# A change to a kernel

A Trainium2 kernel in raw Bass. Each change is traced through the code before it is run; then its result is given, and at the end why.

## The inputs

The reference program's inputs, by name, type and shape:

~~~text
L0_attn_x: float32 [8, 512, 128]
L0_attn_Wq: float32 [128, 128]
L0_attn_bq: float32 [128]
L0_attn_Wk: float32 [128, 128]
L0_attn_bk: float32 [128]
L0_attn_Wv: float32 [128, 128]
L0_attn_bv: float32 [128]
L0_ffn_gate_w: float32 [8, 128]
L0_ffn_experts_gate_up: float32 [8, 352, 128]
L0_ffn_experts_down: float32 [8, 128, 176]
L0_ffn_shared_gate_w: float32 [352, 128]
L0_ffn_shared_up_w: float32 [352, 128]
L0_ffn_shared_down_w: float32 [128, 352]
L0_ffn_shared_expert_gate_w: float32 [1, 128]
~~~

## The kernel

This version passes the check below. Parts that the changes do not touch are left out, as marked.

~~~python
from contextlib import ExitStack
import concourse.bass as bass
from concourse import mybir
F32 = mybir.dt.float32
F32R = mybir.dt.float32r
BF16 = mybir.dt.bfloat16
U32 = mybir.dt.uint32
I32 = mybir.dt.int32
ALU = mybir.AluOpType
ACT = mybir.ActivationFunctionType
AX = mybir.AxisListType
P = 128
B, S, D = 8, 512, 128
TJ = S // P
E, I, SI = 8, 176, 352
K_TOP = 2
R = E + 1
VG = D + R + 1
QKV = 2 * D + VG
SCALE = 1.0 / float(D) ** 0.5
EPS = 1e-5
ST = 3
SROWS = [P, P, SI - 2 * P]
SIZES = (4, 4)
G = len(SIZES)
FIRST = [sum(SIZES[:g]) for g in range(G + 1)]
GB = max(SIZES)
GT = GB * TJ
PAIRS = [-(-(K_TOP * n * TJ + E - 1) // 2) for n in SIZES]
# ... lines 30 to 34 left out
YR = 4
HALF = I + 16
HW = 2 * HALF
WE = 4 * D
BIG = 16384.0
RING = 8
XG_RING = 8
YEV = 4
DX = D + 1
HIDR = 4
# ... lines 45 to 58 stand in the diff
        for b in range(FIRST[g], FIRST[g + 1]):
            rows += of("PV0 PV1 PR SX", b)
        rows += of("RA CN RC RB RD", g)
# ... lines 62 to 82 stand in the diff
    steps = []
    for run in ORDER.split():
        n = int(run[1:])
        steps += left[run[0]][:n]
        del left[run[0]][:n]
# ... lines 88 to 94 stand in the diff
    holder = [None] * ACC
    banks, before = {}, {}
    def take(use, bank):
        banks.setdefault(use, []).append(bank)
        before.setdefault(use, []).append(holder[bank])
        holder[bank] = (*use, len(banks[use]) - 1)
    for use in STEPS:
        if use == ("B", -1):
# ... lines 103 to 114 left out
def moe_attention_layer(nc, x, front, consts, block_no, result_rows, blank, w_su, w_sd, w_ru, w_rd, out):
    x_v = x.rearrange("b (p j) d -> b p (j d)", j=TJ)
    out_v = out.rearrange("b (p j) d -> b p (j d)", j=TJ)
    rows = [nc.dram_tensor(f"rows{g}", (2 * PAIRS[g] * P, DX), F32, kind="Internal").ap() for g in range(G)]
    res = [nc.dram_tensor(f"res{g}", (K_TOP * GB * S + SLOTS, D), F32, kind="Internal").ap() for g in range(G)]
    with ExitStack() as ctx:
        def sb(name, shape, dt=F32):
            return ctx.enter_context(nc.sbuf_tensor(name, shape, dt))
        def pb(name, shape):
            return ctx.enter_context(nc.psum_tensor(name, shape, F32))
        def sem(name):
            return ctx.enter_context(nc.semaphore(name))
        frt = sb("frt", [P, FRONT])
# ... lines 128 to 135 stand in the diff
        blkno = sb("blkno", [1, NBLK])
        dest = sb("dest", [P, K_TOP, GT], I32)
        before = sb("before", [P, P], BF16)
# ... lines 139 to 145 stand in the diff
        wr_hi_f, wr_lo_f = (w[:].rearrange("p e n -> p (e n)") for w in (wr_hi, wr_lo))
        wrd = sb("wrd", [P, E * WE])
# ... lines 148 to 155 stand in the diff
        hid = sb("hid", [P, HIDR, S])
# ... lines 157 to 162 stand in the diff
        at = XG_RING * 2 * DX
        gsil = late[:, at:at + 4 * I].rearrange("p (r k i) -> p r k i", r=2, k=2)
        at += 4 * I
        yev = late[:, at:at + YEV * 2 * D].rearrange("p (r k d) -> p r k d", r=YEV, k=2)
        su_raw = probs[:].rearrange("p j s -> p (j s)")[:, 0:2 * SI]
        yrow = xn[:].rearrange("p b j d -> p (b j d)")[:, 0:B * S].rearrange("p (r w s) -> p r w s", w=2, s=S)
        stats = sb("stats", [P, TJ, 6])
        mv = sb("mv", [P, B, TJ, 2])
        veps = sb("veps", [P, B, TJ])
# ... lines 172 to 180 stand in the diff
        cmp = scr[:, 0:E * KMAX].rearrange("p (e k) -> p e k", e=E)
        is_b = scr[:, 0:GT * E].rearrange("p (t e) -> p t e", t=GT)
        ebc = scr[0:1, E * KMAX:E * KMAX + NBLK * E].rearrange("p (n e) -> p n e", n=NBLK)
        rank = sb("rank", [P, B, TJ, E])
# ... lines 185 to 206 left out
        s_x = [sem(f"x_loaded{b}") for b in range(B)]
        s_front, s_cst, s_su, s_sd, s_rd, s_store = map(
            sem, ["front_loaded", "consts_loaded", "shared_up_loaded", "shared_down_loaded", "routed_down_loaded", "stored"])
        s_ru = [sem("routed_up_loaded0"), sem("routed_up_loaded1")]
        s_xg = [sem(f"rows_loaded{i}") for i in range(XG_RING)]
        s_oz = [sem(f"results_sent{r}") for r in range(YEV)]
        s_dest, s_dloaded = sem("result_rows_set"), sem("result_rows_loaded")
        s_clear = [sem(f"slots_cleared{g}") for g in range(G)]
# ... lines 215 to 230 stand in the diff
            sem, ["gate_made", "up_made", "silu_made", "hid_made", "down_tile"])
        s_cs, s_c1, s_out = map(sem, ["shared_added", "first_added", "summed"])
        s_neg, s_grow, s_share = map(sem, ["shared_logit_kept", "shared_exp", "share_step"])
        s_rx, s_rxhi, s_rxlo, s_rgu, s_rsilu, s_rh = map(
            sem, ["rows_turned", "rows_hi", "rows_lo", "blocks_gate_up", "blocks_silu", "blocks_hid"])
        s_rth, s_rhk, s_rdn, s_yev = map(sem, ["blocks_turned", "blocks_hid_kept", "blocks_down", "results_kept"])
        def tile(b, j):
            return slice(j * P, (j + 1) * P)
        def bank(kind, n, k=0):
            return ps[:, BANKS[kind, n][k]]
# ... lines 241 to 256 left out
        def _(sp):
            def clear_rows(g):
                sp.dma_start(rows[g].rearrange("(p n) d -> p (n d)", p=P), blank[:, 0:2 * PAIRS[g] * DX]).then_inc(s_clear[g], 16)
            sp.dma_start(xs[:, 0], x_v[0]).then_inc(s_x[0], 16)
            sp.dma_start(frt[:], front).then_inc(s_front, 16)
            sp.dma_start(dest[:], result_rows).then_inc(s_dloaded, 16)
            for b in range(1, 4):
                sp.dma_start(xs[:, b], x_v[b]).then_inc(s_x[b], 16)
# ... lines 265 to 269 left out
            for b in range(4, 6):
                sp.dma_start(xs[:, b], x_v[b]).then_inc(s_x[b], 16)
# ... lines 272 to 288 left out
            def load_results(b):
# ... lines 290 to 297 left out
                for w in range(K_TOP):
                    at = (w * GB + lb) * S
                    src = res[g][at:at + S].rearrange("(p j) d -> p (j d)", p=P)
                    sp.dma_start(yrow[:, b % YR, w], src).then_inc(s_back[b], 16)
            for kind, n in STEPS:
# ... lines 303 to 310 left out
                if kind == "C":
                    sp.wait_ge(s_out, n + 1)
                    sp.dma_start(out_v[n], xs[:, n]).then_inc(s_store, 16)
            sp.wait_ge(s_store, 16 * B)
        @block.gpsimd
        def _(pool):
# ... lines 317 to 319 left out
            def inverse_deviation(b):
                pool.wait_ge(s_ve, b + 1)
                if b == 0:
                    pool.wait_ge(s_set, 2)
                nc.gpsimd.tensor_tensor(rstd[:, b], veps[:, b], mhalf[:], ALU.pow).then_inc(s_rstd, 1)
# ... lines 325 to 334 stand in the diff
            def scatter(g, half, w):
                b0, b1 = halves(g)[half]
# ... lines 337 to 349 left out
            def send_results(p):
# ... lines 351 to 353 left out
                for k in range(2):
                    nc.gpsimd.indirect_dma_start(
                        out=res[g], out_offset=bass.IndirectOffsetOnAxis(ap=xg[:, p % XG_RING, k, D:DX].bitcast(U32), axis=0),
# ... lines 357 to 361 left out
            for kind, n in STEPS:
                if kind == "M":
# ... lines 364 to 371 stand in the diff
                    send_results(n)
        @block.scalar
# ... lines 374 to 381 stand in the diff
            def routed_hi(part):
                act.wait_ge(s_ru[part], 16)
                es = slice(part * E // 2, (part + 1) * E // 2)
                nc.scalar.activation(wr_hi[:, es, 0:2 * I], ru_raw[:, es], ACT.Copy).then_inc(s_wrhi, 1)
            def normalise(b):
                act.wait_ge(s_nmr, b + 1)
                for j in range(TJ):
                    nc.scalar.activation(xn[:, b, j, 0:D], xs[:, b, tile(b, j)], ACT.Identity,
                                         bias=nmr[:, b, j:j + 1], scale=rstd[:, b, j:j + 1]).then_inc(s_xn, 1)
            def rows_hi(b):
                r = b % RING
                act.wait_ge(s_xt, b + 1)
# ... lines 394 to 407 stand in the diff
            def gated(b, t):
                M, n = SROWS[t], ST * b + t
                act.wait_ge(s_g, n + 1)
                if n:
# ... lines 412 to 421 stand in the diff
                if b:
# ... lines 423 to 436 stand in the diff
            def block_rows_hi(p):
                if p:
# ... lines 439 to 441 left out
                nc.scalar.activation(xgT_hi[:, p % 2].rearrange("p (k d) -> p k d", k=2), gur[:, :, 2 * I:2 * I + P],
                                     ACT.Copy).then_inc(s_rxhi, 1)
# ... lines 444 to 448 left out
            def keep_results(p):
                act.wait_ge(s_rdn, p + 1)
                if p >= YEV:
                    results_sent(act, p - YEV)
# ... lines 453 to 458 stand in the diff
                    shared_hi()
                if kind in ("W2", "W3"):
                    routed_hi(int(kind[1]) - 2)
                if kind == "N":
# ... lines 463 to 476 stand in the diff
                    gated(n, int(kind[1]))
                if kind in ("E0", "E1", "E2", "E3"):
                    exponentials(n, int(kind[1]))
                if kind in ("T0", "T1", "T2", "T3"):
                    keep_turned(n, int(kind[1]))
                if kind == "B":
# ... lines 483 to 489 left out
        def _(dve):
            def moments(b):
                dve.wait_ge(s_x[b], 16)
                for j in range(TJ):
                    ins = nc.vector.bn_stats(stats[:, j], xs[:, b, tile(b, j)])
                ins.then_inc(s_st, 1)
                dve.wait_ge(s_st, b + 1)
                for j in range(TJ):
                    ins = nc.vector.bn_aggr(mv[:, b, j], stats[:, j])
                ins.then_inc(s_mv, 1)
                dve.wait_ge(s_mv, b + 1)
                nc.vector.tensor_scalar(veps[:, b], mv[:, b, :, 1], EPS, None, ALU.add).then_inc(s_ve, 1)
            def shift(b):
                dve.wait_ge(s_rstd, b + 1)
# ... lines 504 to 538 stand in the diff
                dve.wait_ge(s_share, 2 * b + 1)
                nc.vector.reciprocal(share[:, b], share[:, b]).then_inc(s_share, 1)
            def chosen(g):
# ... lines 542 to 544 left out
                dve.wait_ge(s_rk, RK * FIRST[g + 1])
                nc.vector.tensor_scalar(selb[:, 0:SIZES[g] * TJ], rank[:, FIRST[g]:FIRST[g + 1]].rearrange("p b j e -> p (b j) e"), float(K_TOP), None,
                                        ALU.is_lt).then_inc(s_rt, 1)
            def slots(g):
# ... lines 549 to 556 left out
                nc.vector.tensor_reduce(nblk[:], cmp, AX.X, ALU.add).then_inc(s_rt, 1)
                step(3)
                nc.vector.tensor_tensor(upto[:], nblk[:].unsqueeze(1).broadcast_to([P, E, E]),
                                        upto_e.rearrange("p (a c) -> p a c", a=E), ALU.mult).then_inc(s_rt, 1)
                step(4)
                nc.vector.tensor_reduce(last[:], upto[:], AX.X, ALU.add).then_inc(s_rt, 1)
                step(5)
                nc.vector.tensor_tensor(base[:], last[:], nblk[:], ALU.subtract).then_inc(s_rt, 1)
                step(6)
                nc.vector.scalar_tensor_tensor(out=slot[:, 0:gt], in0=base[:].unsqueeze(1).broadcast_to([P, gt, E]), scalar=float(P),
                                               in1=bank("CN", g)[:, 0:gt * E].rearrange("p (t e) -> p t e", e=E),
                                               op0=ALU.mult, op1=ALU.add).then_inc(s_rt, 1)
                step(7)
                nc.vector.scalar_tensor_tensor(out=m_a[:, 0:gt], in0=selb[:, 0:gt], scalar=-BIG, in1=slot[:, 0:gt],
                                               op0=ALU.mult, op1=ALU.add).then_inc(s_rt, 1)
                nc.vector.scalar_tensor_tensor(out=m_b[:, 0:gt], in0=selb[:, 0:gt], scalar=BIG, in1=slot[:, 0:gt],
                                               op0=ALU.mult, op1=ALU.add).then_inc(s_rt, 1)
                step(8)
                nc.vector.tensor_reduce(x_a[:, 0:gt], m_a[:, 0:gt], AX.X, ALU.min).then_inc(s_rt, 1)
                step(9)
                nc.vector.tensor_reduce(x_b[:, 0:gt], m_b[:, 0:gt], AX.X, ALU.max).then_inc(s_rt, 1)
                ts = slice(FIRST[g] * TJ, FIRST[g + 1] * TJ)
                step(10)
                nc.vector.tensor_scalar(idx[:, 0, ts], x_a[:, 0:gt], BIG, None, ALU.add).then_inc(s_rt, 1)
                step(11)
                nc.vector.tensor_scalar(idx[:, 1, ts], x_b[:, 0:gt], -BIG, None, ALU.add).then_inc(s_rt, 1)
                nc.vector.tensor_tensor(ebc[:, 0:nb], blkno[:, 0:nb].unsqueeze(2).broadcast_to([1, nb, E]),
                                        last[0:1].unsqueeze(1).broadcast_to([1, nb, E]), ALU.is_ge).then_inc(s_rt, 1)
                step(14)
                nc.vector.tensor_reduce(ebs[:, 0:nb], ebc[:, 0:nb], AX.X, ALU.add).then_inc(s_rt, 1)
                step(15)
                nc.vector.tensor_scalar(ebase[:, 2 * FIRST_PAIR[g]:2 * FIRST_PAIR[g + 1]], ebs[:, 0:nb], float(E - 1), float(WE), ALU.min, ALU.mult).then_inc(s_rt, 1)
            def logits_below_max(g):
                gt = SIZES[g] * TJ
                lg = logit[:, FIRST[g]:FIRST[g + 1]].rearrange("p b j r -> p (b j) r")
                nc.vector.tensor_reduce(lmax[:, 0:gt], lg[:, :, 0:E], AX.X, ALU.max).then_inc(s_rt, 1)
                dve.wait_ge(s_rt, g * RT + 17)
                nc.vector.tensor_tensor(ein[:, 0:gt], lg[:, :, 0:E], lmax[:, 0:gt].unsqueeze(2).broadcast_to([P, gt, E]),
                                        ALU.subtract).then_inc(s_rt, 1)
            def weights(g):
# ... lines 597 to 599 left out
                nc.vector.tensor_tensor(is_a[:, 0:gt], m_a[:, 0:gt], x_a[:, 0:gt].unsqueeze(2).broadcast_to([P, gt, E]), ALU.is_equal).then_inc(s_rt, 1)
                nc.vector.tensor_tensor(is_b[:, 0:gt], m_b[:, 0:gt], x_b[:, 0:gt].unsqueeze(2).broadcast_to([P, gt, E]), ALU.is_equal).then_inc(s_rt, 1)
                dve.wait_ge(s_gexp, g + 1)
                nc.vector.tensor_reduce(den[:, 0:gt], eout[:, 0:gt], AX.X, ALU.add).then_inc(s_rt, 1)
                step(19)
                nc.vector.tensor_tensor(is_a[:, 0:gt], is_a[:, 0:gt], eout[:, 0:gt], ALU.mult).then_inc(s_rt, 1)
                step(20)
                nc.vector.tensor_tensor(is_b[:, 0:gt], is_b[:, 0:gt], eout[:, 0:gt], ALU.mult).then_inc(s_rt, 1)
                step(22)
                nc.vector.tensor_reduce(e_a[:, 0:gt], is_a[:, 0:gt], AX.X, ALU.add).then_inc(s_rt, 1)
                step(23)
                nc.vector.tensor_reduce(e_b[:, 0:gt], is_b[:, 0:gt], AX.X, ALU.add).then_inc(s_rt, 1)
# ... lines 612 to 615 left out
                nc.vector.tensor_tensor(w_a[:, ts], e_a[:, 0:gt], rden[:, 0:gt], ALU.mult).then_inc(s_rt, 1)
                nc.vector.tensor_tensor(w_b[:, ts], e_b[:, 0:gt], rden[:, 0:gt], ALU.mult).then_inc(s_rt, 1)
            def routed_lo(part):
                dve.wait_ge(s_wrhi, part + 1)
                es = slice(part * E // 2, (part + 1) * E // 2)
                nc.vector.tensor_tensor(wr_lo[:, es, 0:2 * I], ru_raw[:, es], wr_hi[:, es, 0:2 * I].bitcast(F32), ALU.subtract).then_inc(s_wrlo, 1)
            def product(b, t):
                M, n = SROWS[t], ST * b + t
# ... lines 624 to 626 left out
                    dve.wait_ge(s_dnt, n - HIDR + 1)
                nc.vector.tensor_tensor(hid[0:M, n % HIDR], silu[0:M], bank(f"G{t}", b, 1)[0:M], ALU.mult).then_inc(s_prod, 1)
# ... lines 629 to 637 stand in the diff
                                                         in1=xs[:, b, tile(b, j)], op0=ALU.mult, op1=ALU.add)
                ins.then_inc(s_cs, 1)
            def add_attention(b):
                dve.wait_ge(s_av, b + 1)
                dve.wait_ge(s_cs, b + 1)
                dve.wait_ge(s_pinv, b + 1)
                for j in range(TJ):
                    ins = nc.vector.scalar_tensor_tensor(out=xs[:, b, tile(b, j)], in0=bank("AV", b)[:, tile(b, j)], scalar=pinv[:, b % 2, j:j + 1],
                                                         in1=xs[:, b, tile(b, j)], op0=ALU.mult, op1=ALU.add)
                ins.then_inc(s_ca, 1)
            def add_routed(b):
# ... lines 649 to 651 left out
                for w, (w_of, done) in enumerate(((w_a, s_c1), (w_b, s_out))):
                    if w:
                        dve.wait_ge(s_c1, b + 1)
                    for j in range(TJ):
                        n = b * TJ + j
                        ins = nc.vector.scalar_tensor_tensor(out=xs[:, b, tile(b, j)], in0=yrow[:, b % YR, w, tile(b, j)],
                                                             scalar=w_of[:, n:n + 1], in1=xs[:, b, tile(b, j)],
                                                             op0=ALU.mult, op1=ALU.add)
                    ins.then_inc(done, 1)
            def sums_inverted(b):
                dve.wait_ge(s_exp, (b + 1) * TJ)
                nc.vector.reciprocal(pinv[:, b % 2], psums[:]).then_inc(s_pinv, 1)
            def block_product(p):
# ... lines 665 to 671 left out
                nc.vector.tensor_tensor(hb[:, p % 2].rearrange("p (k i) -> p k i", k=2)[:, :, 0:I], gsil[:, p % 2],
                                        gur[:, :, I:2 * I], ALU.mult).then_inc(s_rh, 1)
            def block_rows_lo(p):
                dve.wait_ge(s_rxhi, p + 1)
                nc.vector.tensor_tensor(xgT_lo[:, p % 2].rearrange("p (k d) -> p k d", k=2), gur[:, :, 2 * I:2 * I + P],
                                        xgT_hi[:, p % 2].bitcast(F32).rearrange("p (k d) -> p k d", k=2),
                                        ALU.subtract).then_inc(s_rxlo, 1)
            def keep_block_hidden(p):
                dve.wait_ge(s_rth, p + 1)
                if p:
# ... lines 682 to 687 stand in the diff
                    routed_lo(int(kind[1]) - 2)
                if kind == "M":
                    moments(n)
                if kind == "N":
                    shift(n)
# ... lines 693 to 699 stand in the diff
                    shares(n)
                if kind == "RA":
# ... lines 702 to 728 left out
        def _(pe):
            def three(out_ap, w_hi, w_lo, m_hi, m_lo, start=True, stop=True):
                nc.tensor.matmul(out_ap, w_lo, m_hi, start=start, stop=False, skip_group_check=True)
                nc.tensor.matmul(out_ap, w_hi, m_hi, start=False, stop=False, skip_group_check=True)
                return nc.tensor.matmul(out_ap, w_hi, m_lo, start=False, stop=stop, skip_group_check=True)
            def left(use):
                kind, n, k = use
                j = int(kind[-1]) if kind[-1].isdigit() else 0
                if kind == "O":
# ... lines 738 to 744 stand in the diff
                use = BEFORE[kind, n][k]
                if use:
                    pe.wait_ge(*left(use))
            def turn_rows(b):
                wait_bank("PX", b)
                for j in range(TJ):
                    pe.wait_ge(s_xn, b * TJ + j + 1)
                    ins = nc.tensor.transpose(bank("PX", b)[:, tile(b, j)], xn[:, b, j, 0:D], ident)
                ins.then_inc(s_xt, 1)
# ... lines 754 to 766 stand in the diff
                    pe.wait_ge(s_tri, 1)
                pe.wait_ge(s_rt, g * RT + 1)
                wait_bank("CN", g)
                counts, gt = bank("CN", g), SIZES[g] * TJ
                chosen = selb[:].rearrange("p t e -> p (t e)")
                nc.tensor.matmul(counts[:, 0:gt * E], before[:], chosen[:, 0:gt * E], start=True, stop=False, skip_group_check=True)
                for s in range(1, gt + 1):
                    ins = nc.tensor.matmul(counts[:, s * E:(gt + 1) * E], ones[:, 0:P], chosen[:, 0:(gt + 1 - s) * E],
                                           start=False, stop=(s == gt), skip_group_check=True)
                ins.then_inc(s_cnt, 1)
            def gate_up(b, t):
                M, n, r = SROWS[t], ST * b + t, b % RING
                if n == 0:
                    pe.wait_ge(s_sulo, 1)
                if t == 0:
                    pe.wait_ge(s_xlo, b + 1)
                for which, ready in ((0, s_g), (1, s_u)):
                    wait_bank(f"G{t}", b, which)
                    cols = slice(which * SI + t * P, which * SI + t * P + M)
                    three(bank(f"G{t}", b, which)[0:M], su_hi[:, cols], su_lo[:, cols], xT_hi[:, r], xT_lo[:, r]).then_inc(ready, 1)
            def down(b, t):
                M, n = SROWS[t], ST * b + t
# ... lines 789 to 793 left out
                for j in range(TJ):
                    ins = nc.tensor.matmul(acc[:, tile(b, j)], hid[0:M, n % HIDR, tile(b, j)], sd[0:M, t * D:(t + 1) * D],
# ... lines 796 to 831 stand in the diff
            def places_of_experts(p):
                g, lp = group_of(p)
                if lp == 0:
                    pe.wait_ge(s_rt, g * RT + 16)
                at = [pe.alloc_register(f"place{2 * p + i}") for i in range(2 * AHEAD)]
                pe.reg_load(at, ebase[0:1, 2 * p:2 * (p + AHEAD)])
                for i, reg in enumerate(at):
                    places[2 * p + i] = pe.snap(reg, donate=True, min_val=0, max_val=(E - 1) * WE)
            def turn_block_rows(p):
# ... lines 841 to 843 left out
                if p == 0:
                    for k in range(2):
                        wait_bank("B", -1, k)
# ... lines 847 to 850 left out
                for k in range(2):
                    ins = nc.tensor.transpose(gur[:, k, 2 * I:2 * I + P], xg[:, p % XG_RING, k, 0:D], ident)
                ins.then_inc(s_rx, 1)
            def blocks_gate_up(p):
# ... lines 855 to 859 left out
                for k in range(2):
                    up = bass.ds(places[2 * p + k], 2 * I)
                    o, at = gur[:, k, 0:2 * I], slice(k * P, (k + 1) * P)
                    ins = three(o, xgT_hi[:, p % 2, at], xgT_lo[:, p % 2, at], wr_hi_f[:, up], wr_lo_f[:, up])
                ins.then_inc(s_rgu, 1)
                if (p + 1) % AHEAD == 0 and p + 1 < NP:
                    places_of_experts(p + 1)
            def turn_block_hidden(p):
                pe.wait_ge(s_rh, p + 1)
                if p == 0:
                    wait_bank("B", -1, 2)
                else:
                    pe.wait_ge(s_rhk, p)
                for at in range(0, HW, P):
                    ins = nc.tensor.transpose(hh[:, at:at + P], hb[:, p % 2, at:at + P], ident)
                ins.then_inc(s_rth, 1)
            def blocks_down(p):
                if p == 0:
                    wait_bank("B", -1, 3)
# ... lines 879 to 883 left out
                for k in range(2):
                    for c in range(2):
                        dn = bass.ds(places[2 * p + k] + (2 * k + c) * D, D)
                        ins = nc.tensor.matmul(xy[:, k * D:(k + 1) * D], hT[:, tile(p, k + c)], wrd[:, dn],
                                               start=(c == 0), stop=(c == 1), skip_group_check=True)
                ins.then_inc(s_rdn, 1)
            pe.wait_ge(s_set, 1)
            for _ in range(90):
# ... lines 892 to 905 stand in the diff
                    attend(n)
                if kind in ("G0", "G1", "G2"):
# ... lines 908 to 910 left out
                if kind in ("S0", "S1", "S2", "S3"):
# ... lines 912 to 924 left out
def kernel(**inputs):
# ... lines 926 to 929 left out
    a = {k.replace("L0_attn_", "").replace("L0_ffn_", "f_"): _np.asarray(v) for k, v in inputs.items()}
    f32 = _np.float32
    pad = _np.zeros((D, 1), f32)
    w_qkvr = _np.concatenate([a["Wq"], a["Wk"], a["Wv"], a["f_gate_w"].T, a["f_shared_expert_gate_w"].T, pad], axis=1)
    tie = _np.zeros((E, E), f32)
# ... lines 935 to 941 stand in the diff
    consts = _np.concatenate([before, _np.tile(steps_k, (P, 1)), _np.tile(upto_e, (P, 1))], axis=1)
    block_no = _np.arange(NBLK).astype(f32).reshape(1, NBLK)
    token = _np.arange(GB)[None, :, None] * S + _np.arange(P)[:, None, None] * TJ + _np.arange(TJ)[None, None, :]
    result_rows = _np.stack([w * GB * S + token.reshape(P, GT) for w in range(K_TOP)], axis=1).astype(_np.int32)
    blank = _np.zeros((SLOTS, DX), _np.int32)
    blank[:, D] = K_TOP * GB * S + _np.arange(SLOTS)
    blank = blank.reshape(P, SLOTS // P * DX).view(f32)
# ... lines 949 to 968 left out
~~~

## The check

Each version is built for the chip and then run in the instruction-level simulator with its race detector on. The run must end, and the outputs must be finite and agree with the reference within bounds. A version can fail by a data race, a semaphore race, a deadlock, NaN or inf, wrong values, a read of memory that it has not written, or a refusal by the build. The simulator fills memory that was never written with NaN and refuses most reads of bytes that still belong to an earlier tile.

## Change 1, to the kernel above

~~~diff
--- before.py
+++ after.py
@@ -45,14 +45,14 @@
 AHEAD = 4
 RT = 28
 RK = 5
-FRONT = QKV + 2 + P + P + E * E
+FRONT = QKV + 2 + P + VG + E * E
 CONSTS = P + E * KMAX + E * E
 def streams():
     def of(text, b):
         return [(t[1:], b - 1) if t[0] == "-" else (t, b) for t in text.split()]
     rows, scattered, att, shared, routed = [], [], [], [], [("B", -1), ("B", 0)]
     for b in range(B):
-        att += of("K Q" + " -AV -AA" * (b > 0) + " S0 S1 E0 E1 S2 S3 E2 E3 PI T0 T1 T2 T3", b)
+        att += of("Q" + " -AV -AA" * (b > 0) + " S0 S1 E0 E1 S2 S3 E2 E3 PI T0 T1 T2 T3", b)
         shared += of("G0 G1 D0 G2 D1 D2 SA", b)
     att += of("-AV -AA", B)
     for g in range(G):
@@ -62,21 +62,20 @@
         scattered += of("FA0 FA1 FB0 FB1", g)
     for p in range(NP):
         routed += of("U", p) + (of("B", p + 1) if p + 1 < NP else []) + of("O", p)
-    return {"W": [(f"W{i}", 0) for i in range(4)], "M": [("M", b) for b in range(B)], "N": [("N", b) for b in range(B)], "X": [("PX", b) for b in range(B)], "F": rows, "V": [("BV", b) for b in range(B)],
+    return {"W": [(w, 0) for w in ("WT", "WM", "W0", "W1", "W2", "W3")], "M": [("M", b) for b in range(B)], "N": [("N", b) for b in range(B)], "X": [("PX", b) for b in range(B)], "F": rows,
             "P": scattered, "Z": [("Z", p) for p in range(NP)], "A": att, "H": shared, "R": routed,
             "Y": [("Y", b) for b in range(B)], "C": [("C", b) for b in range(B)]}
 ORDER = """
-    M1 W1 M1 N1 M1 N1 M1 W1 X1 N1 M1 X1 F2 N1 F1 A2 X2 A1 F4 A2 F3 A1 F1 V1 A1 F3 A1 V1 F1 V1 F2 M1 H1
-    A1 F1 A1 F1 H1 N1 H2 F1 A3 H2 A2 H1 X1 H1 A3 N1 H1 A1 H1 F1 A2 H3 W1 H1 A2 F1 P1 A3 P1 X1 F1 A2 W1
-    H1 A1 F1 A1 H1 P1 A2 P1 H1 M1 H1 F1 H1 A2 H3 M1 F2 H1 N1 A1 N1 A1 X1 R1 X1 A1 Z2 F1 R1 A1 V1 R1 Z1
-    A2 R1 A1 F1 A1 R2 A1 Z1 V1 R1 F3 H1 A1 R2 Z1 F1 Z1 A1 R1 Z1 F1 R1 H1 R2 P1 F1 A1 F1 R1 Z2 R1 P1 A1
-    R1 F1 A1 Z1 F1 R1 A2 P1 R1 Z2 R2 Z1 A1 F1 P1 Z2 R3 A1 F1 R1 A2 R1 A2 R1 F1 Z1 A1 V1 A1 R2 A2 R1 H2
-    R1 H1 A1 H1 R1 A1 R1 H1 A1 R2 A1 H1 Z1 H1 Z1 Y1 Z2 R3 A1 R1 A1 Z1 R1 A1 R1 A2 R1 H1 A2 R2 A2 Y1 R1
-    A1 H1 A2 R1 A1 H1 A1 H1 R2 A5 R2 A1 R1 A1 H1 A1 R1 A1 R1 A1 Z1 R3 A2 H1 R1 A1 V1 R1 H1 R1 Z2 A1 R4
-    A1 R1 A1 Y1 H1 A2 R1 Y1 R1 Z1 H1 A1 H1 A2 R1 A1 R1 A1 R1 Z1 R3 H1 A1 R2 H1 Z1 R3 A1 R3 A1 R1 A1 R2
-    A4 R2 A3 Z1 R2 H1 A1 H1 R2 H1 R4 H2 R1 Z1 A1 R1 A1 R4 Z1 A1 C1 A1 R1 Z1 R1 H1 R3 Z1 R3 Z1 R3 A1 Z4
-    R3 A1 R1 Z1 C1 Z1 R2 Z1 A1 F1 R1 Y1 A1 R3 Y1 R1 A1 C1 R1 A5 C1 A1 Y1 A1 H1 A1 Y1 H1 A2 H1 A2 C1 H3
-    A1 C1 V1 A1 C2
+    M2 N1 M1 N1 W1 M1 X1 W2 N2 W1 M1 F1 M1 P1 F1 A1 X2 F1 H1 X1 A1 F3 A2 F1 A2 F4 H2 A2 F1 A1 F2 N1 F1
+    A1 F2 H1 N1 F1 A1 F1 W1 A2 F1 A1 F1 P1 H1 A1 H1 X1 A1 H2 A1 H2 A2 M1 H1 F1 W1 A1 X1 A2 N1 H2 F2 A1
+    F1 H1 A1 F1 A1 H1 F1 P1 A1 H1 F1 A1 P1 A2 X1 H1 A1 F1 A1 H1 A2 M1 A1 H1 A5 H1 A1 F2 H1 A1 H1 A3 H1
+    A1 R1 H1 A1 R1 H1 R2 Z4 F1 A1 R1 Z1 R2 A1 Z2 R1 N1 A1 R2 P1 X1 R4 A1 F1 A1 R1 A1 Z1 F1 A1 Z1 R1 F1
+    A2 R1 H1 R2 F1 Z1 H1 A1 R1 H1 A2 F2 R2 H1 F1 R1 F1 R1 A1 R1 H1 P1 A1 H1 R2 H1 R2 A1 Z1 A1 R3 A3 P1
+    R1 A1 Z1 R1 A2 H1 A1 R1 A2 Z1 P1 Z1 R1 A2 R1 A1 Z1 H1 Z1 H1 A1 H1 Z1 R2 A1 R1 A1 H1 A1 Z1 R2 A1 R1
+    H1 Z1 H1 F1 A4 R1 H1 A1 R1 Z1 A1 Z1 A4 Y1 F1 H2 R1 H1 Z2 A1 Y1 A1 R1 A1 R2 H1 A1 R1 A1 R1 Z1 R1 Y1
+    A1 R4 A1 R2 A1 Z1 R3 A1 R6 A1 R3 Z1 A1 R1 H1 Z1 A1 R2 H1 A1 R3 A1 R2 Y1 R1 H1 R1 C1 Z1 R2 H2 A2 R1
+    C1 R1 A1 R1 H1 A1 R2 Z1 R1 Z1 R1 A1 R2 Z1 A1 Z1 R4 A1 R3 H1 R2 Z1 A1 Y1 R3 H1 R2 Z1 R2 H1 Z1 Y1 R1
+    C1 R1 Z1 A1 R1 Z1 A1 R3 A1 R6 Y1 Z1 R2 A4 Y1 A2 C1 A1 H2 A1 H1 A2 Z1 A2 Z1 A1 C2 A1 C2
 """
 def program_order():
     left = streams()
@@ -88,7 +87,7 @@
     return steps
 STEPS = program_order()
 GUR, HH, XY, ACC = 3, 5, 6, 7
-HOLDS = {"K": 1, "Q": 1, "G0": 2, "G1": 2, "G2": 2, "PX": 1, "PV0": 1, "PV1": 1, "CN": 1, "AV": 1}
+HOLDS = {"WT": 1, "WM": 1, "Q": 1, "G0": 2, "G1": 2, "G2": 2, "PX": 1, "PV0": 1, "PV1": 1, "CN": 1, "AV": 1}
 HOLDS.update({f"{k}{j}": 1 for k in "ST" for j in range(TJ)})
 def bank_turns():
     turn = list(range(ACC))
@@ -128,8 +127,8 @@
         wq_raw = frt[:, 0:QKV]
         bqk = frt[:, QKV:QKV + 2]
         ident = frt[:, QKV + 2:QKV + 2 + P]
-        bv_row = frt[:, QKV + 2 + P:QKV + 2 + 2 * P]
-        tie = frt[:, QKV + 2 + 2 * P:FRONT]
+        bv_row = frt[:, QKV + 2 + P:QKV + 2 + P + VG]
+        tie = frt[:, QKV + 2 + P + VG:FRONT]
         cst = sb("cst", [P, CONSTS])
         steps_k = cst[:, P:P + E * KMAX]
         upto_e = cst[:, P + E * KMAX:CONSTS]
@@ -139,7 +138,10 @@
         ones = sb("ones", [P, P], BF16)
         mhalf = sb("mhalf", [P, TJ])
         bqs = sb("bqs", [P, 1])
-        wq_hi, wq_lo = sb("wq_hi", [P, QKV], F32R), sb("wq_lo", [P, QKV], F32R)
+        rowc = sb("rowc", [P, 1])
+        rowk = sb("rowk", [P, B, TJ])
+        wm_hi, wm_lo = sb("wm_hi", [P, D], F32R), sb("wm_lo", [P, D], F32R)
+        wv_hi, wv_lo = sb("wv_hi", [P, VG], F32R), sb("wv_lo", [P, VG], F32R)
         su_hi, su_lo = sb("su_hi", [P, 2 * SI], F32R), sb("su_lo", [P, 2 * SI], F32R)
         sd = sb("sd", [P, ST * D])
         wr_hi, wr_lo = sb("wr_hi", [P, E, WE], F32R), sb("wr_lo", [P, E, WE], F32R)
@@ -148,8 +150,9 @@
         xs = sb("xs", [P, B, S])
         xn = sb("xn", [P, B, TJ, DX])
         xT_hi, xT_lo = sb("xT_hi", [P, RING, S], F32R), sb("xT_lo", [P, RING, S], F32R)
-        v = sb("v", [P, RING, TJ, D])
-        kT, qT = sb("kT", [P, S]), sb("qT", [P, S])
+        v = sb("v", [P, B, TJ, VG])
+        logit = v[:, :, :, D:VG]
+        qT_hi, qT_lo = sb("qT_hi", [P, S], F32R), sb("qT_lo", [P, S], F32R)
         pT = sb("pT", [P, TJ, S])
         probs = sb("probs", [P, TJ, S])
         silu = sb("silu", [P, S])
@@ -157,6 +160,7 @@
         xgT_hi, xgT_lo = sb("xgT_hi", [P, 2, 2 * P], F32R), sb("xgT_lo", [P, 2, 2 * P], F32R)
         hb = sb("hb", [P, 2, HW])
         hT = sb("hT", [P, HW])
+        wqT, wkT, bq_cols = hT[:, 0:D], hT[:, D:2 * D], hT[:, 2 * D:3 * D]
         late = sb("late", [P, XG_RING * 2 * DX + 4 * I + YEV * 2 * D])
         ru_raw = late[:, 0:E * 2 * I].rearrange("p (e n) -> p e n", e=E)
         xg = late[:, 0:XG_RING * 2 * DX].rearrange("p (r k d) -> p r k d", r=XG_RING, k=2)
@@ -172,9 +176,9 @@
         rstd = sb("rstd", [P, B, TJ])
         nmr = sb("nmr", [P, B, TJ])
         nmax = sb("nmax", [P, TJ])
+        drop = sb("drop", [P, TJ])
         psums = sb("psums", [P, TJ])
         pinv = sb("pinv", [P, 2, TJ])
-        logit = sb("logit", [P, B, TJ, R])
         scr = sb("scr", [P, max(2 * TJ * E * E, E * (KMAX + NBLK))])
         diff = scr[:, 0:TJ * E * E].rearrange("p (j a c) -> p j a c", j=TJ, a=E)
         beats = scr[:, TJ * E * E:2 * TJ * E * E].rearrange("p (j a c) -> p j a c", j=TJ, a=E)
@@ -215,16 +219,19 @@
         s_scat = [[sem(f"scattered{g}_{h}") for h in range(2)] for g in range(G)]
         s_back = [sem(f"results_loaded{b}") for b in range(B)]
         s_set, s_tri, s_pad = sem("constants_set"), sem("triangle_cast"), sem("unused_set")
-        s_bqs, s_wqhi, s_wqlo = sem("bq_scaled"), sem("qkv_hi"), sem("qkv_lo")
+        s_wt, s_wtk, s_bqc, s_wm, s_wmhi, s_wmlo = map(
+            sem, ["qk_turned", "qk_turned_kept", "bq_cols_set", "qk_product", "qk_product_hi", "qk_product_lo"])
+        s_wvhi, s_wvlo = sem("v_weights_hi"), sem("v_weights_lo")
         s_suhi, s_sulo = map(sem, ["su_hi_made", "su_lo_made"])
         s_wrhi, s_wrlo = sem("routed_hi"), sem("routed_lo")
-        s_st, s_mv, s_ve, s_rstd, s_nmr, s_xn, s_xb = map(
-            sem, ["stats_made", "moments_made", "var_eps", "rstd_made", "shift_made", "xn_made", "bv_added"])
-        s_xt, s_xhi, s_xlo, s_v, s_vk, s_rk = map(
-            sem, ["xT_made", "xT_hi_made", "xT_lo_made", "v_made", "v_kept", "rank_step"])
+        s_st, s_mv, s_ve, s_rstd, s_nmr, s_xn = map(
+            sem, ["stats_made", "moments_made", "var_eps", "rstd_made", "shift_made", "xn_made"])
+        s_xt, s_xhi, s_xlo, s_v, s_rk = map(
+            sem, ["xT_made", "xT_hi_made", "xT_lo_made", "v_made", "rank_step"])
         s_rt, s_cnt, s_gexp = sem("route_step"), sem("counted"), sem("router_exp")
-        s_k, s_q, s_kk, s_qk = map(sem, ["k_made", "q_made", "k_kept", "q_kept"])
-        s_sc, s_max, s_exp, s_pinv = map(sem, ["scores_made", "max_made", "probs_exp", "sum_inverted"])
+        s_q, s_qhi, s_qlo = map(sem, ["q_made", "q_hi_made", "q_lo_made"])
+        s_sc, s_max, s_drop, s_exp, s_pinv, s_rowk = map(
+            sem, ["scores_made", "max_made", "max_with_row", "probs_exp", "sum_inverted", "row_terms"])
         s_pt, s_ptk, s_av, s_ca = map(
             sem, ["pT_made", "pT_kept", "attended", "att_added"])
         s_g, s_u, s_silu, s_prod, s_dnt = map(
@@ -325,10 +332,6 @@
             def shared_lo():
                 pool.wait_ge(s_suhi, 1)
                 nc.gpsimd.tensor_tensor(su_lo[:], su_raw, su_hi[:].bitcast(F32), ALU.subtract).then_inc(s_sulo, 1)
-            def add_bv(b):
-                pool.wait_ge(s_xn, (b + 1) * TJ)
-                xb = xs[:, b].rearrange("p (j d) -> p j d", j=TJ)
-                nc.gpsimd.tensor_tensor(xb, xb, bv_row.unsqueeze(1).broadcast_to([P, TJ, D]), ALU.add).then_inc(s_xb, 1)
             def rows_of_results(g, b0, b1, w):
                 at = dest[:, w].rearrange("p (b j) -> p b j", j=TJ)[:, b0 - FIRST[g]:b1 - FIRST[g]]
                 nc.gpsimd.tensor_copy(xn[:, b0:b1, :, D].bitcast(I32), at).then_inc(s_dest, 1)
@@ -364,8 +367,6 @@
                     inverse_deviation(n)
                 if kind == "W1":
                     shared_lo()
-                if kind == "BV":
-                    add_bv(n)
                 if kind in ("FA0", "FA1", "FB0", "FB1"):
                     scatter(n, int(kind[2]), "AB".index(kind[1]))
                 if kind == "Z":
@@ -374,8 +375,14 @@
         def _(act):
             def front_hi():
                 act.wait_ge(s_front, 16)
-                nc.scalar.activation(wq_hi[:, 0:D], wq_raw[:, 0:D], ACT.Copy, scale=SCALE)
-                nc.scalar.activation(wq_hi[:, D:QKV], wq_raw[:, D:QKV], ACT.Copy).then_inc(s_wqhi, 1)
+                nc.scalar.activation(wv_hi[:, 0:VG - 1], wq_raw[:, 2 * D:QKV - 1], ACT.Copy).then_inc(s_wvhi, 1)
+            def keep_turned_weights():
+                act.wait_ge(s_wt, 1)
+                nc.scalar.activation(hT[:, 0:2 * D], bank("WT", 0)[:, 0:2 * D], ACT.Copy).then_inc(s_wtk, 1)
+            def product_hi():
+                act.wait_ge(s_wm, 1)
+                nc.scalar.activation(wv_hi[:, VG - 1:VG], bank("WM", 0)[:, D + 3:D + 4], ACT.Copy, scale=SCALE)
+                nc.scalar.activation(wm_hi[:], bank("WM", 0)[:, 0:D], ACT.Copy, scale=SCALE).then_inc(s_wmhi, 1)
             def shared_hi():
                 act.wait_ge(s_su, 16)
                 nc.scalar.activation(su_hi[:], su_raw, ACT.Copy).then_inc(s_suhi, 1)
@@ -394,14 +401,6 @@
                 if b >= RING:
                     act.wait_ge(s_u, ST * (b - RING + 1))
                 nc.scalar.activation(xT_hi[:, r], bank("PX", b), ACT.Copy).then_inc(s_xhi, 1)
-            def values_kept(b, c):
-                r = b % RING
-                act.wait_ge(s_v, 2 * b + c + 1)
-                if b >= RING:
-                    act.wait_ge(s_av, b - RING + 1)
-                nc.scalar.activation(v[:, r, 2 * c:2 * c + 2],
-                                     bank(f"PV{c}", b)[:, 0:2 * VG].rearrange("p (k c) -> p k c", k=2)[:, :, 0:D],
-                                     ACT.Copy).then_inc(s_vk, 1)
             def router_exp(g):
                 act.wait_ge(s_rt, g * RT + 18)
                 nc.scalar.activation(eout[:, 0:SIZES[g] * TJ], ein[:, 0:SIZES[g] * TJ], ACT.Exp).then_inc(s_gexp, 1)
@@ -412,10 +411,10 @@
                     act.wait_ge(s_prod, n)
                 nc.scalar.activation(silu[0:M], bank(f"G{t}", b)[0:M], ACT.Silu).then_inc(s_silu, 1)
             def exponentials(b, j):
-                act.wait_ge(s_max, b * TJ + j + 1)
+                act.wait_ge(s_drop, b * TJ + j + 1)
                 if b == 0 and j == 0:
                     act.wait_ge(s_sulo, 1)
-                nc.scalar.activation(probs[:, j], bank(f"S{j}", b), ACT.Exp, bias=nmax[:, j:j + 1],
+                nc.scalar.activation(probs[:, j], bank(f"S{j}", b), ACT.Exp, bias=drop[:, j:j + 1],
                                      accum_out=psums[:, j:j + 1]).then_inc(s_exp, 1)
             def keep_turned(b, j):
                 act.wait_ge(s_pt, b * TJ + j + 1)
@@ -423,14 +422,10 @@
                     act.wait_ge(s_av, b)
                 nc.scalar.activation(pT[:, :, tile(b, j)], bank(f"T{j}", b).rearrange("p (s q) -> p s q", s=TJ),
                                      ACT.Copy).then_inc(s_ptk, 1)
-            def keep_keys(b):
-                act.wait_ge(s_k, b + 1)
-                nc.scalar.activation(kT[:], bank("K", b), ACT.Identity, bias=bqk[:, 1:2]).then_inc(s_kk, 1)
-            def keep_queries(b):
-                if b == 0:
-                    act.wait_ge(s_bqs, 1)
+            def queries_hi(b):
+                act.wait_ge(s_wmlo, 1)
                 act.wait_ge(s_q, b + 1)
-                nc.scalar.activation(qT[:], bank("Q", b), ACT.Identity, bias=bqs[:]).then_inc(s_qk, 1)
+                nc.scalar.activation(qT_hi[:], bank("Q", b), ACT.Identity, bias=bqs[:]).then_inc(s_qhi, 1)
             def shared_exp(b):
                 act.wait_ge(s_neg, b + 1)
                 nc.scalar.activation(growth[:, b], neg[:, b], ACT.Exp).then_inc(s_grow, 1)
@@ -453,6 +448,10 @@
                 nc.scalar.activation(yev[:, p % YEV], xy[:, 0:2 * D].rearrange("p (k d) -> p k d", k=2),
                                      ACT.Copy).then_inc(s_yev, 1)
             for kind, n in STEPS:
+                if kind == "WT":
+                    keep_turned_weights()
+                if kind == "WM":
+                    product_hi()
                 if kind == "W0":
                     front_hi()
                 if kind == "W1":
@@ -463,14 +462,10 @@
                     normalise(n)
                 if kind == "PX":
                     rows_hi(n)
-                if kind in ("PV0", "PV1"):
-                    values_kept(n, int(kind[2]))
                 if kind == "RB":
                     router_exp(n)
-                if kind == "K":
-                    keep_keys(n)
                 if kind == "Q":
-                    keep_queries(n)
+                    queries_hi(n)
                 if kind == "SX":
                     shared_exp(n)
                 if kind in ("G0", "G1", "G2"):
@@ -504,35 +499,51 @@
                 nc.vector.scalar_tensor_tensor(out=nmr[:, b], in0=mv[:, b, :, 0], scalar=-1.0, in1=rstd[:, b],
                                                op0=ALU.mult, op1=ALU.mult).then_inc(s_nmr, 1)
             def front_lo():
+                dve.wait_ge(s_wvhi, 1)
+                nc.vector.tensor_tensor(wv_lo[:, 0:VG - 1], wq_raw[:, 2 * D:QKV - 1], wv_hi[:, 0:VG - 1].bitcast(F32),
+                                        ALU.subtract).then_inc(s_wvlo, 1)
+            def bq_in_columns():
                 dve.wait_ge(s_front, 16)
-                nc.vector.tensor_scalar(bqs[:], bqk[:, 0:1], SCALE, None, ALU.mult).then_inc(s_bqs, 1)
-                dve.wait_ge(s_wqhi, 1)
-                nc.vector.scalar_tensor_tensor(out=wq_lo[:, 0:D], in0=wq_raw[:, 0:D], scalar=SCALE,
-                                               in1=wq_hi[:, 0:D].bitcast(F32), op0=ALU.mult, op1=ALU.subtract)
-                nc.vector.tensor_tensor(wq_lo[:, D:QKV], wq_raw[:, D:QKV], wq_hi[:, D:QKV].bitcast(F32),
-                                        ALU.subtract).then_inc(s_wqlo, 1)
+                nc.vector.tensor_copy(bq_cols, bqk[:, 0:1].broadcast_to([P, P])).then_inc(s_bqc, 1)
+            def product_lo():
+                made = bank("WM", 0)
+                dve.wait_ge(s_wmhi, 1)
+                nc.vector.scalar_tensor_tensor(out=wv_lo[:, VG - 1:VG], in0=made[:, D + 3:D + 4], scalar=SCALE,
+                                               in1=wv_hi[:, VG - 1:VG].bitcast(F32), op0=ALU.mult, op1=ALU.subtract)
+                nc.vector.tensor_scalar(bqs[:], made[:, D:D + 1], SCALE, None, ALU.mult)
+                nc.vector.tensor_scalar(rowc[:], made[:, D + 5:D + 6], SCALE, None, ALU.mult)
+                nc.vector.scalar_tensor_tensor(out=wm_lo[:], in0=made[:, 0:D], scalar=SCALE, in1=wm_hi[:].bitcast(F32),
+                                               op0=ALU.mult, op1=ALU.subtract).then_inc(s_wmlo, 1)
+            def queries_lo(b):
+                dve.wait_ge(s_qhi, b + 1)
+                nc.vector.scalar_tensor_tensor(out=qT_lo[:], in0=bank("Q", b), scalar=bqs[:], in1=qT_hi[:].bitcast(F32),
+                                               op0=ALU.add, op1=ALU.subtract).then_inc(s_qlo, 1)
             def rows_lo(b):
                 r = b % RING
                 dve.wait_ge(s_xhi, b + 1)
                 nc.vector.tensor_tensor(xT_lo[:, r], bank("PX", b), xT_hi[:, r].bitcast(F32), ALU.subtract).then_inc(s_xlo, 1)
-            def logits_kept(b, c):
-                va = bank(f"PV{c}", b)[:, 0:2 * VG].rearrange("p (k c) -> p k c", k=2)
-                dve.wait_ge(s_vk, 2 * b + c + 1)
-                nc.vector.tensor_copy(logit[:, b, 2 * c:2 * c + 2], va[:, :, D:D + R]).then_inc(s_rk, 1)
+            def values_kept(b, c):
+                if b == 0:
+                    dve.wait_ge(s_front, 16)
+                dve.wait_ge(s_v, 2 * b + c + 1)
+                nc.vector.tensor_tensor(v[:, b, 2 * c:2 * c + 2],
+                                        bank(f"PV{c}", b)[:, 0:2 * VG].rearrange("p (k c) -> p k c", k=2),
+                                        bv_row.unsqueeze(1).broadcast_to([P, 2, VG]), ALU.add).then_inc(s_rk, 1)
             def ranks(b):
                 dve.wait_ge(s_rk, RK * b + 2)
                 le = logit[:, b, :, 0:E]
                 nc.vector.tensor_tensor(diff, le.unsqueeze(2).broadcast_to([P, TJ, E, E]),
                                         le.unsqueeze(3).broadcast_to([P, TJ, E, E]), ALU.subtract).then_inc(s_rk, 1)
                 dve.wait_ge(s_rk, RK * b + 3)
-                if b == 0:
-                    dve.wait_ge(s_front, 16)
                 nc.vector.tensor_tensor(beats, diff,
                                         tie.rearrange("p (a c) -> p a c", a=E).unsqueeze(1).broadcast_to([P, TJ, E, E]),
                                         ALU.is_gt).then_inc(s_rk, 1)
                 dve.wait_ge(s_rk, RK * b + 4)
                 nc.vector.tensor_reduce(rank[:, b], beats, AX.X, ALU.add).then_inc(s_rk, 1)
                 nc.vector.tensor_scalar(neg[:, b], logit[:, b, :, E], -1.0, 87.0, ALU.mult, ALU.min).then_inc(s_neg, 1)
+                if b == 0:
+                    dve.wait_ge(s_wmlo, 1)
+                nc.vector.tensor_scalar(rowk[:, b], logit[:, b, :, R], rowc[:], None, ALU.add).then_inc(s_rowk, 1)
             def shares(b):
                 dve.wait_ge(s_grow, b + 1)
                 nc.vector.tensor_scalar(share[:, b], growth[:, b], 1.0, None, ALU.add).then_inc(s_share, 1)
@@ -629,9 +640,13 @@
             def row_max(b, j):
                 dve.wait_ge(s_sc, b * TJ + j + 1)
                 nc.vector.tensor_reduce(nmax[:, j:j + 1], bank(f"S{j}", b), AX.X, ALU.max, negate=True).then_inc(s_max, 1)
+                dve.wait_ge(s_max, b * TJ + j + 1)
+                dve.wait_ge(s_rowk, b + 1)
+                nc.vector.scalar_tensor_tensor(out=drop[:, j:j + 1], in0=nmax[:, j:j + 1], scalar=rowk[:, b, j:j + 1],
+                                               in1=rowk[:, b, j:j + 1], op0=ALU.subtract, op1=ALU.add).then_inc(s_drop, 1)
             def add_shared(b):
                 dve.wait_ge(s_dnt, ST * (b + 1))
-                dve.wait_ge(s_xb, b + 1)
+                dve.wait_ge(s_xn, (b + 1) * TJ)
                 dve.wait_ge(s_share, 2 * b + 2)
                 for j in range(TJ):
                     ins = nc.vector.scalar_tensor_tensor(out=xs[:, b, tile(b, j)], in0=acc[:, tile(b, j)], scalar=share[:, b, j:j + 1],
@@ -682,6 +697,12 @@
                     dve.wait_ge(s_rdn, p)
                 nc.vector.tensor_copy(hT[:], hh[:, 0:HW]).then_inc(s_rhk, 1)
             for kind, n in STEPS:
+                if kind == "WT":
+                    bq_in_columns()
+                if kind == "WM":
+                    product_lo()
+                if kind == "Q":
+                    queries_lo(n)
                 if kind == "W0":
                     front_lo()
                 if kind in ("W2", "W3"):
@@ -693,7 +714,7 @@
                 if kind == "PX":
                     rows_lo(n)
                 if kind in ("PV0", "PV1"):
-                    logits_kept(n, int(kind[2]))
+                    values_kept(n, int(kind[2]))
                 if kind == "PR":
                     ranks(n)
                 if kind == "SX":
@@ -738,7 +759,7 @@
                     return s_yev, NP
                 if kind in ("G0", "G1", "G2"):
                     return (s_silu, s_prod)[k], ST * n + j + 1
-                return {"K": (s_kk, n + 1), "Q": (s_qk, n + 1), "S": (s_exp, TJ * n + j + 1), "T": (s_ptk, TJ * n + j + 1),
+                return {"WT": (s_wtk, 1), "WM": (s_wmlo, 1), "Q": (s_qlo, n + 1), "S": (s_exp, TJ * n + j + 1), "T": (s_ptk, TJ * n + j + 1),
                         "PX": (s_xlo, n + 1), "PV": (s_rk, RK * n + j + 1), "CN": (s_rt, n * RT + 7),
                         "AV": (s_ca, n + 1)}[kind.rstrip("0123")]
             def wait_bank(kind, n, k=0):
@@ -754,13 +775,13 @@
             def values(b, c):
                 r = b % RING
                 if b == 0:
-                    pe.wait_ge(s_wqlo, 1)
+                    pe.wait_ge(s_wvlo, 1)
+                    pe.wait_ge(s_wmlo, 1)
                 wait_bank(f"PV{c}", b)
                 pe.wait_ge(s_xlo, b + 1)
-                wv = slice(2 * D, 2 * D + VG)
                 for k in range(2):
                     at = tile(b, 2 * c + k)
-                    ins = three(bank(f"PV{c}", b)[:, k * VG:(k + 1) * VG], xT_hi[:, r, at], xT_lo[:, r, at], wq_hi[:, wv], wq_lo[:, wv])
+                    ins = three(bank(f"PV{c}", b)[:, k * VG:(k + 1) * VG], xT_hi[:, r, at], xT_lo[:, r, at], wv_hi[:], wv_lo[:])
                 ins.then_inc(s_v, 1)
             def count(g):
                 if g == 0:
@@ -796,36 +817,45 @@
                                            start=(t == 0 and j == 0), stop=(t == ST - 1), skip_group_check=True)
                 ins.then_inc(s_dnt, 1)
             def scores(b, j):
+                r = b % RING
                 if j == 0:
-                    pe.wait_ge(s_kk, b + 1)
-                    pe.wait_ge(s_qk, b + 1)
+                    pe.wait_ge(s_qlo, b + 1)
                 wait_bank(f"S{j}", b)
-                nc.tensor.matmul(bank(f"S{j}", b), qT[:, tile(b, j)], kT[:], start=True, stop=True).then_inc(s_sc, 1)
+                three(bank(f"S{j}", b), qT_hi[:, tile(b, j)], qT_lo[:, tile(b, j)], xT_hi[:, r], xT_lo[:, r]).then_inc(s_sc, 1)
             def turn_probs(b, j):
                 wait_bank(f"T{j}", b)
                 pe.wait_ge(s_exp, b * TJ + 4)
                 for s in range(TJ):
                     ins = nc.tensor.transpose(bank(f"T{j}", b)[:, s * P:(s + 1) * P], probs[:, j, s * P:(s + 1) * P], ident)
                 ins.then_inc(s_pt, 1)
-            def keys(b):
+            def turn_weights():
+                pe.wait_ge(s_front, 16)
+                wait_bank("WT", 0)
+                nc.tensor.transpose(bank("WT", 0)[:, 0:D], wq_raw[:, 0:D], ident)
+                nc.tensor.transpose(bank("WT", 0)[:, D:2 * D], wq_raw[:, D:2 * D], ident).then_inc(s_wt, 1)
+            def weights_product():
+                o = bank("WM", 0)
+                wait_bank("WM", 0)
+                pe.wait_ge(s_wtk, 1)
+                pe.wait_ge(s_bqc, 1)
+                nc.tensor.matmul(o[:, 0:D], wqT, wkT, start=True, stop=True, skip_group_check=True)
+                nc.tensor.matmul(o[:, D:D + 2], wkT, bqk, start=True, stop=True, skip_group_check=True)
+                nc.tensor.matmul(o[:, D + 2:D + 4], wqT, bqk, start=True, stop=True, skip_group_check=True)
+                nc.tensor.matmul(o[:, D + 4:D + 6], bq_cols, bqk, start=True, stop=True, skip_group_check=True).then_inc(s_wm, 1)
+            def queries(b):
                 r = b % RING
                 if b == 0:
-                    pe.wait_ge(s_wqlo, 1)
+                    pe.wait_ge(s_wmlo, 1)
                 pe.wait_ge(s_xlo, b + 1)
-                wait_bank("K", b)
-                three(bank("K", b), wq_hi[:, D:2 * D], wq_lo[:, D:2 * D], xT_hi[:, r], xT_lo[:, r]).then_inc(s_k, 1)
-            def queries(b):
-                r = b % RING
                 wait_bank("Q", b)
-                three(bank("Q", b), wq_hi[:, 0:D], wq_lo[:, 0:D], xT_hi[:, r], xT_lo[:, r]).then_inc(s_q, 1)
+                three(bank("Q", b), wm_hi[:], wm_lo[:], xT_hi[:, r], xT_lo[:, r]).then_inc(s_q, 1)
             def attend(b):
-                r = b % RING
                 pe.wait_ge(s_ptk, (b + 1) * TJ)
-                pe.wait_ge(s_vk, 2 * b + 2)
+                pe.wait_ge(s_rk, RK * b + 2)
                 wait_bank("AV", b)
                 for j in range(TJ):
                     for s in range(TJ):
-                        ins = nc.tensor.matmul(bank("AV", b)[:, tile(b, j)], pT[:, s, tile(b, j)], v[:, r, s],
+                        ins = nc.tensor.matmul(bank("AV", b)[:, tile(b, j)], pT[:, s, tile(b, j)], v[:, b, s, 0:D],
                                                start=(s == 0), stop=(s == TJ - 1), skip_group_check=True)
                 ins.then_inc(s_av, 1)
             places = {}
@@ -892,14 +922,16 @@
                 nc.tensor.matmul(acc[:, 0:P], ones[:], ones[:], start=True, stop=True)
             pe.wait_ge(s_front, 16)
             for kind, n in STEPS:
+                if kind == "WT":
+                    turn_weights()
+                if kind == "WM":
+                    weights_product()
                 if kind == "PX":
                     turn_rows(n)
                 if kind in ("PV0", "PV1"):
                     values(n, int(kind[2]))
                 if kind == "CN":
                     count(n)
-                if kind == "K":
-                    keys(n)
                 if kind == "Q":
                     queries(n)
                 if kind == "AV":
@@ -935,7 +967,7 @@
     for e in range(E):
         tie[e, :e] = -1.2e-38
     front = _np.concatenate([w_qkvr, _np.stack([a["bq"], a["bk"]], axis=1), _np.eye(P, dtype=f32),
-                             _np.tile(a["bv"].reshape(1, D), (P, 1)), _np.tile(tie.reshape(1, E * E), (P, 1))], axis=1)
+                             _np.tile(_np.concatenate([a["bv"], _np.zeros(VG - D, f32)]).reshape(1, VG), (P, 1)), _np.tile(tie.reshape(1, E * E), (P, 1))], axis=1)
     before = _np.triu(_np.ones((P, P), f32), 1)
     steps_k = _np.tile((_np.arange(KMAX) * P).astype(f32).reshape(1, KMAX), (E, 1)).reshape(1, E * KMAX)
     upto_e = _np.tril(_np.ones((E, E), f32)).reshape(1, E * E)
~~~

### Trace

1. Hunks in order.
- `FRONT`: bias row becomes VG wide. Streams: K and V vanish, W becomes six steps, `ORDER` is new.
- `HOLDS`: WT and WM replace K.
- Buffers: `wq_hi/lo` become `wm_hi/lo` and `wv_hi/lo`; `v` is [P,8,4,138] with `logit` as its tail; `kT`/`qT` become `qT_hi/lo`; `rowc`, `rowk`, `drop` are new; `wqT`, `wkT`, `bq_cols` alias `hT`.
- Semaphores: eight leave, twelve arrive.
- Pool: `add_bv` is removed.
- ACT: weight products, `queries_hi`, and exp biased by `drop`.
- DVE: products' low parts, `queries_lo`, `values_kept`, `rowk`, `drop`; `add_shared` waits on `s_xn`.
- PE: `turn_weights`, `weights_product`, and three-pass scores against xT.
- Host: bias padded with zeros.

2. Widths. R=9, VG=128+9+1=138, QKV=394. The source `wq_raw[:, 2*D:QKV-1]` has 137 columns and so has `wv_hi[:, 0:VG-1]`; column 137 comes from WM. The host row is 128 + 10 = 138. HW=2*192=384=3*128, so the three aliases fill `hT` exactly. A PV bank takes 276 floats and WM 134, both under 512. SBUF per partition: v and logit together grow by 128 bytes, weights shrink by 1024, and the rest adds about 200, so the total falls.

3. Is the algebra right? The transposes put Wq^T and Wk^T in `hT`. `matmul(o, wqT, wkT)` gives Wq Wk^T = M. `three(..., wm, xT)` gives M^T x_i. Column D is Wk bq, scaled into `bqs` and added. Scores are then (M^T x_i + Wk bq)·x_j, scaled once. The missing terms x_i·Wq bk and bq·bk do not depend on j, so softmax cancels them. D+3 is Wq bk and D+5 is bq·bk, so `rowk` holds that row term. `drop` = nmax − rowk + rowk, which is nmax up to rounding and is shared by the whole row and its `psums`. Adding bv to v adds bv after division by the sum. The columns agree.

4. Who writes before the first read? WT: PE waits `s_front` 16; ACT copies after `s_wt` 1. WM: PE waits `s_wtk` and `s_bqc`, so all three parts of `hT` exist. The several `start=True` matmuls in one bank: the Trainium skill's PSUM page says first_mm clears bits, not data, and each range here is complete in one matmul, so earlier columns survive.

5. Bank sharing in WM. ACT's two activations end with `s_wmhi`; DVE waits `s_wmhi` 1 before touching `made`. The first activation carries no increment, but the ScalarE queue is strict FIFO by the Trainium skill's TensorE page, and the increment sits on the later one. `left(WM)` is `(s_wmlo, 1)`, DVE's last read. No two engines are in the bank together.

6. Same-engine reads on DVE. `rowc` is written without its own increment; `ranks(0)` waits `s_wmlo` 1, posted by a later DVE instruction. `bqs` feeds ACT after `s_wmlo`; `queries_lo` waits `s_qhi`, which follows it. `drop` waits `s_max` b*4+j+1 and `s_rowk` b+1. `ranks` waits `s_rk` 5b+2, covering both `values_kept`; the five increments per b match RK=5.

7. Reuse. `qT_hi` for b+1: ACT waits `s_q` b+2, a matmul issued after S3 of b; matmuls complete in program order. `qT_lo` follows `s_qhi`. `drop` column j for b+1: DVE waits `s_sc`, whose matmul follows T0(b), which waited `s_exp` 4b+4. `v` has no ring now, and xT has RING=8=B. `hT`: block hidden writes follow far later than WM, which DVE itself has observed complete.

8. Does removing `add_bv` lose ordering? It guarded xs behind normalise. `add_shared` now waits `s_xn` (b+1)*4, the same guard taken directly; Pool no longer writes xs. The `s_front` wait once in `beats` moved to `values_kept(0)`, earlier on the same queue.

9. Does DVE block on its own `s_rowk`? PR(b) must precede S0(b). PR is F item 3, 7, 11, 15, 24, 28, 32, 36; S0 is A item 2, 18, 34, 50, 66, 82, 98, 114. In `ORDER`: F1, F1, A1 (Q0), X2, F1 (item 3), then A1 (S0 of 0). At A18 F is already past 21; at A34 F is 29; by F36, on line 5, A is still well below 114. Every PR comes first.

10. W order: W1 gives WT, W2 gives WM and W0, the next W1 gives shared weights, and the last two W1 give W2 and W3. PV0 of 0 is the first F, after WM and W0. Six in total. X counts stay behind N counts: X4 after N4, X8 after N8.

11. P1 now stands after a single F. Can Pool, blocked in scatter, starve routing? Before that P1, M totals 6, so rstd of batches 0 to 5 and `shared_lo` are issued. Group 0 needs batches 0 to 3, and F1 to F21 stand before the second P. With `add_bv` gone, Pool owes routing nothing else. M for batch 6 sits after P2, and N for batch 6 comes after RC of group 0. No cycle; the hidden body of `scatter` is not printed.

12. P5, the first scatter of group 1, stands at F32 with M at 8 and seven Z items before it. Those need O0 to O6, R item 23. RC of group 1 is F40, where R is 23. ACT's O(p) waits for result p−4, so O11 (item 38) would be the first to need a Z behind P5; R reaches only 23 by RC. The eight-slot xg ring likewise first needs such a Z at block pair 15. No cycle.

13. Y and C: Y8 precedes C4 in `ORDER`. SP would wait for DVE's fourth sum, whose load is already issued, and nothing between needs SP. That closes. C counts 8 and Y counts 8.

14. Operand legality: one PSUM tensor input per DVE instruction, all new writes fp32-sized, no Pool access to PSUM, and `logit`'s (b j) merge has stride VG throughout. Semaphores grow by four; the full total is not counted here, though nothing suggests that they run out.

15. Forecast. The riskiest new access is DVE's read of `rowk` in `row_max`, a possible self-wait; it closes by the order PR(b) before S0(b). The early P1 closes by the six M before it. A small remainder rests on unprinted lines of bank turns and scatter. A pass is expected.

Verdict before the run: it passes the check (chance of passing: 86 in 100).

### Result

The version passed the check. It also gave the right result on a Trainium2 chip.

## Why change 1 passed

A near version deadlocked:

~~~text
DeadlockException: Deadlock detected!
simulate(): machine quiescent with 5 timeline(s) still parked — deadlock:
  Core 0: SP is stuck at I-179 (UnconditionalBranch, just after kernel.py:256): stored (Sem113) is 0 and must be >= 128. Nothing found on this core adds to it.
  Core 0: PE is stuck at I-187 (EventSemaphore, just after kernel.py:912): barrier_Pool_Activation_PE_DVE_SP_release (Sem97) is 0 and must be >= 1. PL I-194 (EventSemaphore) would add 4, but comes 1 instruction after I-193, where PL is stuck.
[cut]
~~~

From that version to this one:

~~~diff
--- before.py
+++ after.py
@@ -67,4 +67,14 @@
             "Y": [("Y", b) for b in range(B)], "C": [("C", b) for b in range(B)]}
 ORDER = """
+    M2 N1 M1 N1 W1 M1 X1 W2 N2 W1 M1 F1 M1 P1 F1 A1 X2 F1 H1 X1 A1 F3 A2 F1 A2 F4 H2 A2 F1 A1 F2 N1 F1
+    A1 F2 H1 N1 F1 A1 F1 W1 A2 F1 A1 F1 P1 H1 A1 H1 X1 A1 H2 A1 H2 A2 M1 H1 F1 W1 A1 X1 A2 N1 H2 F2 A1
+    F1 H1 A1 F1 A1 H1 F1 P1 A1 H1 F1 A1 P1 A2 X1 H1 A1 F1 A1 H1 A2 M1 A1 H1 A5 H1 A1 F2 H1 A1 H1 A3 H1
+    A1 R1 H1 A1 R1 H1 R2 Z4 F1 A1 R1 Z1 R2 A1 Z2 R1 N1 A1 R2 P1 X1 R4 A1 F1 A1 R1 A1 Z1 F1 A1 Z1 R1 F1
+    A2 R1 H1 R2 F1 Z1 H1 A1 R1 H1 A2 F2 R2 H1 F1 R1 F1 R1 A1 R1 H1 P1 A1 H1 R2 H1 R2 A1 Z1 A1 R3 A3 P1
+    R1 A1 Z1 R1 A2 H1 A1 R1 A2 Z1 P1 Z1 R1 A2 R1 A1 Z1 H1 Z1 H1 A1 H1 Z1 R2 A1 R1 A1 H1 A1 Z1 R2 A1 R1
+    H1 Z1 H1 F1 A4 R1 H1 A1 R1 Z1 A1 Z1 A4 Y1 F1 H2 R1 H1 Z2 A1 Y1 A1 R1 A1 R2 H1 A1 R1 A1 R1 Z1 R1 Y1
+    A1 R4 A1 R2 A1 Z1 R3 A1 R6 A1 R3 Z1 A1 R1 H1 Z1 A1 R2 H1 A1 R3 A1 R2 Y1 R1 H1 R1 C1 Z1 R2 H2 A2 R1
+    C1 R1 A1 R1 H1 A1 R2 Z1 R1 Z1 R1 A1 R2 Z1 A1 Z1 R4 A1 R3 H1 R2 Z1 A1 Y1 R3 H1 R2 Z1 R2 H1 Z1 Y1 R1
+    C1 R1 Z1 A1 R1 Z1 A1 R3 A1 R6 Y1 Z1 R2 A4 Y1 A2 C1 A1 H2 A1 H1 A2 Z1 A2 Z1 A1 C2 A1 C2
 """
 def program_order():
~~~

The order string could most easily have broken this change: `program_order` emits only what `ORDER` names, and `SP` ends with `sp.wait_ge(s_store, 16 * B)`, which is 128. Only the `C` steps add to `s_store`, 16 each, so all eight must be named. The new string names `C` eight times (1 + 1 + 1 + 1 + 2 + 2), giving 128.

In the near version `ORDER` is empty, so `STEPS` is empty and every engine's step loop does nothing. No store is issued. The message fits: `stored (Sem113) is 0 and must be >= 128`, with "Nothing found on this core adds to it". `PE` at the barrier is likely only a consequence, since the barrier release sits behind a stuck Pool instruction. The deciding rule, that a wait needs enough increments, comes from the code and the message.

Inside the filled string, the tightest new dependency is `dve.wait_ge(s_rowk, b + 1)` in `row_max`. `DVE` itself posts `s_rowk` in `ranks`. PR(0) is F item 3, placed just before the `A1` that is S0(0), so `DVE` does not wait on its own later work. Moving S0 ahead of PR was not run.

The trace in hindsight. Steps 9 to 13 decided it by reading `ORDER` as queue order. Step 9 is false at "at A18 F is already past 21": F is exactly 21 there, and F22 comes after A19. Its conclusion stands, since PR(1) is item 7. Step 13 counted C as 8 without tying that to the final wait of 128, which is the near version's failure. Steps 11 to 13 rest partly on left-out bodies of scatter, result sending and result loading; the pass settles those doubts for this order, as it does the unprinted bank turns and the semaphore total.

To carry over. When a change rewrites a step-order string that generates every engine's program, count the storing steps against the final wait, and check that each new same-engine wait comes after the step that posts it.
